# A change to a kernel

A Trainium2 kernel in raw Bass. Each change is traced through the code before it is run; then its result is given, and at the end why.

## The kernel

This version passes the check below.

~~~python
from contextlib import ExitStack
import concourse.bass as bass
from concourse import mybir
F32 = mybir.dt.float32
I32 = mybir.dt.int32
ALU = mybir.AluOpType
ACT = mybir.ActivationFunctionType
AX = mybir.AxisListType
P = 128
EPS = 1e-5
class Step:
    def __init__(self, count, n, base=0, unroll=1, turn=None):
        self.count, self.n, self.base, self.unroll, self.turn = count, n, base, unroll, turn
    def number(self, k=0):
        return self.n + k if self.turn is None else self.turn * self.unroll + (self.base + self.n + k)
    def least(self, k=0):
        return self.base + self.n + k
    def there(self, k=0):
        return self.turn is not None or 0 <= self.n + k < self.count
    def of(self, size, k=0):
        use, place = divmod(self.n + k, size)
        if self.turn is None:
            return use, place
        return self.turn * (self.unroll // size) + (self.base // size + use), place
    def do(self, stage, k=0, ring=2):
        if self.there(k):
            stage(*self.of(2, k), *(self.of(ring, k) if ring != 2 else ()))
def run(eng, count, loops, behind, body):
    done = 0
    for begin, end, unroll in loops:
        assert begin % unroll == 0 and end % unroll == 0
        for n in range(done, begin):
            body(Step(count, n))
        with eng.Fori(0, (end - begin) // unroll) as turn:
            turn = eng.snap(turn)
            for n in range(unroll):
                body(Step(count, n, begin, unroll, turn))
        done = end
    for n in range(done, count + behind):
        body(Step(count, n))
def gnn_layer(nc, x, src, dst, edge_attr, W1_f, b1_f, W2_f, b2_f, W1_r, b1_r, W2_r, b2_r, Wn1, bn1, Wn2, bn2, out):
    N, D = x.shape
    E = src.shape[0]
    M = W2_f.shape[1]
    assert D == 64 and M == P
    SRC, DST = 0, 1
    JT = 2
    KB = 2 * JT
    NT = -(-E // (P * JT)) * JT
    NB = NT // JT
    PAIRS = NB // 2
    TB = NT // 2
    TAIL = E - (NT - 1) * P
    RING = 4
    assert NB % 2 == 0 and 0 < TAIL < P and TB < P
    SPARE = N
    PAD = SPARE + KB * P
    ROWS = -(-(PAD + 2 * P) // P) * P
    ZC = (ROWS - N) * M // P
    G = 8
    WIN = G * P
    NW = -(-N // WIN)
    NRING = 4
    LASTP = (N - (NW - 1) * WIN) // G
    KEPT = NW // NRING
    MORE = 10
    MORE_FROM = KEPT - MORE
    assert NW % 2 == 0 and N % G == 0 and G * D == 2 * KB * D and 2 * KEPT <= PAIRS and 4 * KEPT <= NB
    table = nc.dram_tensor("table", (ROWS, M), F32, kind="Internal").ap()
    numbers = nc.dram_tensor("numbers", (2, NT * P), I32, kind="Internal").ap()
    behind_nodes = table[N:ROWS, :].rearrange("r m -> (r m)").rearrange("(p c) -> p c", p=P)
    with ExitStack() as ctx:
        def sb(name, shape, dt=F32):
            return ctx.enter_context(nc.sbuf_tensor(name, shape, dt))
        def sem(name):
            return ctx.enter_context(nc.semaphore(name))
        def sems(name):
            return [sem(f"{name}{s}") for s in range(2)]
        bank = [ctx.enter_context(nc.psum_tensor(f"bank{b}", [P, 512], F32)) for b in range(8)]
        ident = sb("ident", [P, P])
        earlier = sb("earlier", [P, KB * P])
        spare = sb("spare", [P, KB])
        eps = sb("eps", [P, 1])
        zeros = sb("zeros", [P, ZC])
        w1_ends = sb("w1_ends", [P, 2, M])
        w1_edge = sb("w1_edge", [D, 2, M])
        w2 = sb("w2", [P, 2, M])
        w2t = sb("w2t", [P, 2, M])
        w2n = sb("w2n", [P, 2, M])
        wn1_agg = sb("wn1_agg", [P, M])
        wn1_h = sb("wn1_h", [P, 2, M])
        wn2 = sb("wn2", [P, D])
        b1 = sb("b1", [P, 2])
        b2 = sb("b2", [P, 2])
        b2_wide = sb("b2_wide", [P, 2, P])
        b2n = sb("b2n", [P, KB, M])
        bn1_col = sb("bn1_col", [P, 1])
        bn2_col = sb("bn2_col", [P, 1])
        ends_int = sb("ends_int", [TB, 2, 2, P], I32)
        ends_row = sb("ends_row", [TB, 2, 2, P])
        ends_col = sb("ends_col", [P, NT, 2])
        def two(name, shape, dt=F32):
            return [sb(f"{name}{s}", [P] + shape, dt) for s in range(2)]
        edge_in = two("edge_in", [JT, D])
        others = two("others", [JT, 2, P], I32)
        ids = two("ids", [KB])
        gather_first = sb("gather_first", [P, NB * KB], I32)
        gather_at = [sb(f"gather_at{p}", [P, KB], I32) for p in range(RING)]
        got_even = sb("got_even", [P, PAIRS, KB * D])
        got_odd = [sb(f"got_odd{p}", [P, 1, KB * D]) for p in range(RING)]
        sums = two("sums", [KB])
        centred = two("centred", [KB, D])
        squares = two("squares", [KB, D])
        var = two("var", [KB])
        std = two("std", [KB])
        rstd = two("rstd", [KB])
        h_ends = two("h_ends", [KB, D])
        turned = two("turned", [JT * P])
        turned_edge = [sb(f"turned_edge{s}", [D, JT * P]) for s in range(2)]
        hidden = two("hidden", [2, JT * P])
        message = two("message", [KB, M])
        same = two("same", [KB, KB * P])
        junk = two("junk", [KB, KB * P], mybir.dt.bfloat16)
        before = two("before", [KB])
        to_spare = two("to_spare", [KB])
        moved = two("moved", [KB])
        scatter_at = two("scatter_at", [KB], I32)
        to_send = two("to_send", [KB, M])
        nx = [sb(f"nx{p}", [P, G, D]) for p in range(NRING)]
        ntab = [same[p // 2][:, :, :].rearrange("p a b -> p (a b)")[:, p % 2 * G * M:(p % 2 + 1) * G * M]
                for p in range(NRING)]
        all_sums = sb("all_sums", [P, NW, G])
        all_rstd = sb("all_rstd", [P, NW, G])
        ncentred = two("ncentred", [G, D])
        nsquares = two("nsquares", [G, D])
        nvar = two("nvar", [G])
        nstd = two("nstd", [G])
        nh = [sb(f"nh{p}", [P, G, D]) for p in range(NRING)]
        nxh = [sb(f"nxh{p}", [P, G, D]) for p in range(NRING - 1)]
        kept_more = sb("kept_more", [P, MORE, G * D])
        nturned = two("nturned", [G // 2 * P])
        nhidden = two("nhidden", [G * P])
        nout = two("nout", [G, D])
        s_params = sem("params_in")
        s_wn1h = sem("wn1_h_in")
        s_padded = sem("pad_numbers_written")
        s_ends = sem("ends_in")
        s_numbers = sem("numbers_stored")
        s_zeros = sem("zeros_made")
        s_table0 = sem("behind_nodes_zeroed")
        s_filled = sem("constants_filled")
        s_const = sem("constants_ready")
        s_rowf = sem("ends_as_float")
        s_b2wide = sem("b2_widened")
        s_setup_pe = sem("setup_products")
        s_setup_ev = sem("setup_copied")
        s_edge_in = sems("edge_in_")
        s_others = sems("others_in_")
        s_gat = [sem(f"gather_at_ready{p}") for p in range(RING)]
        s_got = [sem(f"rows_gathered{p}") for p in range(RING)]
        s_got_even = sem("even_rows_gathered")
        s_first = sem("gather_first_ready")
        s_sums = sems("sums_ready")
        s_centred = sems("centred_ready")
        s_squared = sems("squares_ready")
        s_var = sems("var_ready")
        s_std = sems("std_ready")
        s_rstd = sems("rstd_ready")
        s_h = sems("h_ends_ready")
        s_turn = sems("transposed")
        s_turned = sems("turned_ready")
        s_l1 = sems("layer1_done")
        s_hidden = sems("hidden_ready")
        s_l2 = sems("layer2_done")
        s_message = sems("message_ready")
        s_ids = sems("ids_ready")
        s_same = sems("same_ready")
        s_before = sems("before_counted")
        s_tospare = sems("to_spare_ready")
        s_moved = sems("moved_ready")
        s_sat = sems("scatter_at_ready")
        s_joined = sems("joined")
        s_send = sems("to_send_ready")
        s_added = sems("rows_added")
        s_gathers_begun = sem("gathers_begun")
        s_scatters_begun = sem("scatters_begun")
        b_x = [sem(f"b_x_in{p}") for p in range(NRING)]
        b_sums = sems("b_sums_ready")
        b_centred = sems("b_centred_ready")
        b_squared = sems("b_squares_ready")
        b_var = sems("b_var_ready")
        b_std = sems("b_std_ready")
        b_rstd = sems("b_rstd_ready")
        b_h = sems("b_h_ready")
        b_turn = sems("b_transposed")
        b_turned = sems("b_turned_ready")
        b_product = sems("b_product_done")
        b_rows = sems("b_rows_ready")
        b_stored = sems("b_rows_stored")
        e_means = sem("e_scaled_means_ready")
        e_x = [sem(f"e_x_in{p}") for p in range(NRING)]
        e_h = sems("e_h_ready")
        e_xh = sems("e_x_plus_h")
        e_stored = [sem(f"e_x_plus_h_stored{p}") for p in range(NRING - 1)]
        n_x = [sem(f"n_x_plus_h_in{p}") for p in range(NRING - 1)]
        n_tab = [sem(f"n_table_in{p}") for p in range(NRING)]
        n_turned = sems("n_table_transposed")
        n_hidden = sems("n_hidden_ready")
        n_l2 = sems("n_layer2_done")
        n_biased = sems("n_layer2_biased")
        n_back = sems("n_layer2_transposed")
        n_out = sems("n_out_ready")
        n_stored = sems("n_stored")
        N_PARAMS = 16
        block = ctx.enter_context(nc.Block())
        def first(i):
            return isinstance(i, int) and i == 0
        def in_ring(w, k):
            place = w.of(NRING, k)[1]
            return not (place == NRING - 1 or place == 1 and MORE_FROM <= w.least(k) // NRING < KEPT)
        def skipped(w, k):
            return MORE if w.of(NRING, k)[1] == 1 and w.least(k) // NRING >= KEPT else 0
        def kept_slot(w, k):
            turn, place = w.of(NRING, k)
            if place == 1:
                return kept_more[:, bass.ds(turn - MORE_FROM, 1), :].rearrange("p a (g d) -> p (a g) d", d=D)
            return got_even[:, bass.ds(2 * turn, 2), :].rearrange("p a (g d) -> p (a g) d", d=D)
        @block.sync
        def _(sp):
            def param(to, of):
                sp.dma_start(to, of).then_inc(s_params, 16)
            def set_up():
                for k in range(NRING):
                    Step(NW, 0).do(load_x_begin, k, ring=NRING)
                for half in range(2):
                    sp.dma_start(wn1_h[half * D:(half + 1) * D, half, :], Wn1[M:M + D, :]).then_inc(s_wn1h, 16)
                sp.wait_ge(s_padded, 2)
                full = TB * P
                rest = (TB - 1) * P
                for end, a in ((SRC, src), (DST, dst)):
                    sp.dma_start(ends_int[:, end, 0, :], a[0:full].rearrange("(t p) -> t p", p=P)).then_inc(s_ends, 16)
                    sp.dma_start(ends_int[0:TB - 1, end, 1, :],
                                 a[full:full + rest].rearrange("(t p) -> t p", p=P)).then_inc(s_ends, 16)
                    sp.dma_start(ends_int[TB - 1:TB, end, 1, 0:TAIL],
                                 a[full + rest:E].rearrange("(t p) -> t p", t=1)).then_inc(s_ends, 16)
                param(w2[:, 0, :], W2_r)
                param(w2[:, 1, :], W2_f)
                param(wn1_agg[:, :], Wn1[0:M, :])
                param(b2[:, 0:1], b2_r.rearrange("(p a) -> p a", a=1))
                param(b2[:, 1:2], b2_f.rearrange("(p a) -> p a", a=1))
                param(w1_ends[:, 1, :], W1_f[0:2 * D, :])
                param(w1_ends[0:D, 0, :], W1_r[D:2 * D, :])
                param(w1_ends[D:2 * D, 0, :], W1_r[0:D, :])
                param(w1_edge[:, 0, :], W1_r[2 * D:3 * D, :])
                param(w1_edge[:, 1, :], W1_f[2 * D:3 * D, :])
                param(b1[:, 0:1], b1_r.rearrange("(p a) -> p a", a=1))
                param(b1[:, 1:2], b1_f.rearrange("(p a) -> p a", a=1))
                param(wn2[:, :], Wn2)
                param(bn1_col[:, :], bn1.rearrange("(p a) -> p a", a=1))
                for k in range(NRING, 6):
                    Step(NW, 0).do(load_x_begin, k, ring=NRING)
                for half in range(2):
                    param(bn2_col[half * D:(half + 1) * D, :], bn2.rearrange("(p a) -> p a", a=1))
                sp.wait_ge(s_ends, 6 * 16)
                for end in (SRC, DST):
                    sp.dma_start(numbers[end, :].rearrange("(b t p) -> t b p", b=2, p=P),
                                 ends_int[:, end, :, :]).then_inc(s_numbers, 16)
            def load(i, s):
                last = isinstance(i, int) and i == PAIRS - 1 and s == 1
                first_edge = (2 * i + s) * (JT * P)
                if not first(i):
                    sp.wait_ge(s_turn[s], i)
                    sp.wait_ge(s_same[s], i)
                if last:
                    sp.dma_start(edge_in[s][:, 0, :],
                                 edge_attr[first_edge:first_edge + P, :]).then_inc(s_edge_in[s], 16)
                    sp.dma_start(edge_in[s][0:TAIL, 1, :], edge_attr[first_edge + P:E, :]).then_inc(s_edge_in[s], 16)
                else:
                    sp.dma_start(edge_in[s][:, :, :], edge_attr[bass.ds(first_edge, JT * P), :]
                                 .rearrange("(j p) d -> p j d", p=P)).then_inc(s_edge_in[s], 16)
                for end in (SRC, DST):
                    sp.dma_start(others[s][:, :, end, :],
                                 numbers[end:end + 1, bass.ds(first_edge, JT * P)]
                                 .rearrange("a (j p) -> a j p", p=P).to_broadcast([P, JT, P])
                                 ).then_inc(s_others[s], 16)
            def node_rows(a, i, s):
                return a[bass.ds((2 * i + s) * WIN, WIN), :].rearrange("(p g) d -> p (g d)", g=G)
            def is_last(i, s):
                return isinstance(i, int) and 2 * i + s == NW - 1
            def last_rows(a):
                return a[(NW - 1) * WIN:N, :].rearrange("(p g) d -> p (g d)", g=G)
            def load_window(a, i, s, to, landed):
                if is_last(i, s):
                    sp.dma_start(to[0:LASTP, :], last_rows(a)).then_inc(landed, 16)
                else:
                    sp.dma_start(to, node_rows(a, i, s)).then_inc(landed, 16)
            def store_window(a, i, s, of, stored):
                if is_last(i, s):
                    sp.dma_start(last_rows(a), of[0:LASTP, :]).then_inc(stored, 16)
                else:
                    sp.dma_start(node_rows(a, i, s), of).then_inc(stored, 16)
            def flat(a):
                return a[:, :, :].rearrange("p g d -> p (g d)")
            def load_x_begin(i, s, turn, place):
                if not first(turn):
                    sp.wait_ge(b_centred[s], i - 1)
                load_window(x, i, s, flat(nx[place]), b_x[place])
            def store_rows(i, s):
                sp.wait_ge(b_rows[s], 2 * (i + 1))
                store_window(table[0:N, :], i, s, nhidden[s][:, :], b_stored[s])
            def begin(w):
                w.do(load_x_begin, 6, ring=NRING)
                w.do(store_rows, -1)
                if w.least() == 3:
                    sp.wait_ge(s_numbers, 32)
                    load(0, 0)
                    load(0, 1)
                    sp.wait_ge(s_zeros, 1)
                    sp.dma_start(behind_nodes, zeros[:, :]).then_inc(s_table0, 16)
            set_up()
            run(sp, NW, [(4, 88, 4)], 1, begin)
            def load_x_edge(i, s, turn, place):
                if not first(turn):
                    sp.wait_ge(e_xh[s], i - 1)
                else:
                    sp.wait_ge(b_centred[s], NW // 2)
                load_window(x, i, s, flat(nx[place]), e_x[place])
            def store_xh(w, k):
                if not w.there(k) or not in_ring(w, k):
                    return
                i, s = w.of(2, k)
                sp.wait_ge(e_xh[s], i + 1)
                place = w.of(NRING, k)[1]
                store_window(out, i, s, flat(nxh[place]), e_stored[place])
            def batch(w):
                if w.least() >= 2:
                    w.do(load)
                w.do(load_x_edge, 2, ring=NRING)
                store_xh(w, -1)
            for k in range(2):
                Step(NW, 0).do(load_x_edge, k, ring=NRING)
            run(sp, NB, [(4, MORE_FROM * NRING, 4), (MORE_FROM * NRING, 92, 4)], 1, batch)
            def load_xh(w, k):
                if not w.there(k) or not in_ring(w, k):
                    return
                i, s = w.of(2, k)
                turn, place = w.of(NRING, k)
                if not first(turn):
                    sp.wait_ge(n_out[s], i - 1)
                load_window(out, i, s, flat(nx[place]), n_x[place])
            def load_table(i, s, turn, place):
                if not first(turn):
                    sp.wait_ge(n_turned[s], 2 * (i - 1))
                load_window(table[0:N, :], i, s, ntab[place], n_tab[place])
            def store(i, s):
                sp.wait_ge(n_out[s], i + 1)
                store_window(out, i, s, flat(nout[s]), n_stored[s])
            for place, turns in ((0, KEPT + 1), (1, KEPT + 1 - MORE), (2, KEPT)):
                sp.wait_ge(e_stored[place], 16 * turns)
            for s in range(2):
                sp.wait_ge(e_xh[s], NW // 2)
            for k in range(NRING):
                load_xh(Step(NW, 0), k)
            for s in range(2):
                sp.wait_ge(s_added[s], 16 * KB * PAIRS)
            for k in range(3):
                Step(NW, 0).do(load_table, k, ring=NRING)
            def window(w):
                w.do(load_table, 3, ring=NRING)
                w.do(store, -2)
                if w.least() >= 2:
                    load_xh(w, 2)
            split = (MORE_FROM - 1) * NRING
            run(sp, NW, [(4, split, NRING), (split, 92, NRING)], 2, window)
            for s in range(2):
                sp.wait_ge(n_stored[s], 16 * (NW // 2))
        @block.gpsimd
        def _(pool):
            for end in (SRC, DST):
                pool.iota(ends_int[:, end, :, :], pattern=[[0, 2], [1, P]], base=PAD + end * P,
                          channel_multiplier=0).then_inc(s_padded, 1)
            pool.iota(spare[:, :], pattern=[[P, KB]], base=SPARE, channel_multiplier=1,
                      allow_small_or_imprecise_dtypes=True).then_inc(s_const, 1)
            pool.memset(ident[:, :], 0.0).then_inc(s_filled, 1)
            pool.memset(earlier[:, :], 1.0).then_inc(s_filled, 1)
            pool.wait_ge(s_filled, 2)
            pool.affine_select(out=ident[:, :], in_=ident[:, :], compare_op=ALU.not_equal, fill=1.0, base=0,
                               pattern=[[-1, P]], channel_multiplier=1).then_inc(s_const, 1)
            tail = earlier[:, (KB - 1) * P:]
            pool.affine_select(out=tail, in_=tail, compare_op=ALU.is_gt, fill=0.0, base=0,
                               pattern=[[-1, P]], channel_multiplier=1).then_inc(s_const, 1)
            def gather(to, numbers, landed, tiles=range(KB)):
                for k in tiles:
                    pool.indirect_dma_start(to[:, k * D:(k + 1) * D], None, x,
                                            bass.IndirectOffsetOnAxis(ap=numbers[:, k:k + 1], axis=0)
                                            ).then_inc(landed, 16)
            def scatter(i, s):
                pool.wait_ge(s_sat[s], i + 1)
                pool.wait_ge(s_send[s], i + 1)
                if s == 1:
                    pool.wait_ge(s_added[0], 16 * KB * (i + 1))
                elif not first(i):
                    pool.wait_ge(s_added[1], 16 * KB * i)
                else:
                    pool.wait_ge(s_table0, 16)
                    for q in range(2):
                        pool.wait_ge(b_stored[q], 16 * (NW // 2))
                pool.sem_inc(s_scatters_begun, 1)
                for k in range(KB):
                    pool.indirect_dma_start(table, bass.IndirectOffsetOnAxis(ap=scatter_at[s][:, k:k + 1], axis=0),
                                            to_send[s][:, k, :], None, compute_op=ALU.add).then_inc(s_added[s], 16)
            def gather_odd(w):
                pair = w.of(2, 2 * RING)[0]
                turn, place = w.of(2 * RING, 2 * RING)
                place //= 2
                half = w.n % 2
                if half == 0:
                    pool.wait_ge(s_gat[place], turn)
                    pool.wait_ge(s_centred[1], pair - RING + 1)
                    pool.sem_inc(s_gathers_begun, 1)
                gather(got_odd[place][:, 0, :], gather_at[place], s_got[place],
                       range(half * JT, (half + 1) * JT))
            pool.wait_ge(s_first, 1)
            for i in range(PAIRS):
                if i < RING:
                    gather(got_odd[i][:, 0, :], gather_first[:, (2 * i + 1) * KB:(2 * i + 2) * KB], s_got[i])
                gather(got_even[:, i, :], gather_first[:, 2 * i * KB:(2 * i + 1) * KB], s_got_even)
            def batch(w):
                w.do(scatter)
                if w.there(2 * RING):
                    gather_odd(w)
            run(pool, NB, [(8, 88, 2 * RING)], 0, batch)
        @block.scalar
        def _(act):
            def square(i, s):
                act.wait_ge(s_centred[s], i + 1)
                if not first(i):
                    act.wait_ge(s_var[s], i)
                act.activation(squares[s][:, :, :], centred[s][:, :, :], ACT.Square,
                               scale=D ** -0.5).then_inc(s_squared[s], 1)
            def root(i, s):
                act.wait_ge(s_var[s], i + 1)
                act.activation(std[s][:, :], var[s][:, :], ACT.Sqrt, bias=eps[:, 0:1]).then_inc(s_std[s], 1)
            def copy_turned(i, s):
                act.wait_ge(s_turn[s], i + 1)
                if not first(i):
                    act.wait_ge(s_l1[s], i)
                act.copy(turned[s][:, :], bank[s][:, 0:JT * P]).then_inc(s_turned[s], 1)
                act.copy(turned_edge[s][:, :], bank[s][0:D, JT * P:2 * JT * P]).then_inc(s_turned[s], 1)
            def relu(i, s):
                act.wait_ge(s_l1[s], i + 1)
                if not first(i):
                    act.wait_ge(s_l2[s], i)
                for end in (SRC, DST):
                    act.activation(hidden[s][:, end, :], bank[2 + s][:, end * JT * P:(end + 1) * JT * P], ACT.Relu,
                                   bias=b1[:, end:end + 1]).then_inc(s_hidden[s], 1)
            def copy_sums(i, s):
                act.wait_ge(s_joined[s], i + 1)
                if not first(i):
                    act.wait_ge(s_added[s], 16 * KB * i)
                act.copy(to_send[s][:, :, :].rearrange("p k m -> p (k m)"), bank[6 + s][:, :]).then_inc(s_send[s], 1)
            def h_window(w, groups):
                if not w.there():
                    return
                i, s = w.of(2)
                turn, place = w.of(NRING)
                if groups[0] == 0:
                    act.wait_ge(e_x[place], 16 * (turn + 1))
                    if not first(i):
                        act.wait_ge(e_xh[s], i)
                at = bass.ds(w.number(), 1)
                for g in groups:
                    last = act.activation(nh[s][:, g, :], nx[place][:, g, :], ACT.Relu,
                                          bias=all_sums[:, at, g:g + 1].rearrange("p a g -> p (a g)"),
                                          scale=all_rstd[:, at, g:g + 1].rearrange("p a g -> p (a g)"))
                if groups[-1] == G - 1:
                    last.then_inc(e_h[s], 1)
            def batch(w):
                w.do(root)
                w.do(relu, -1)
                h_window(w, range(G // 2))
                w.do(square, 1)
                w.do(copy_sums, -2)
                w.do(copy_turned)
                h_window(w, range(G // 2, G))
            def square_begin(i, s):
                act.wait_ge(b_centred[s], i + 1)
                if not first(i):
                    act.wait_ge(b_var[s], i)
                act.activation(nsquares[s][:, :, :], ncentred[s][:, :, :], ACT.Square,
                               scale=D ** -0.5).then_inc(b_squared[s], 1)
            def root_begin(i, s):
                act.wait_ge(b_var[s], i + 1)
                act.activation(nstd[s][:, :], nvar[s][:, :], ACT.Sqrt, bias=eps[:, 0:1]).then_inc(b_std[s], 1)
            def copy_begin(i, s):
                act.wait_ge(b_turn[s], i + 1)
                if not first(i):
                    act.wait_ge(b_product[s], i)
                act.copy(nturned[s][:, :], bank[s][:, :]).then_inc(b_turned[s], 1)
            def copy_rows(half):
                def copy(i, s):
                    act.wait_ge(b_product[s], i + 1)
                    if not first(i):
                        act.wait_ge(b_stored[s], 16 * i)
                    act.copy(nhidden[s][:, half * 512:(half + 1) * 512], bank[2 + 2 * s + half][:, :]
                             ).then_inc(b_rows[s], 1)
                return copy
            def begin(w):
                w.do(root_begin, 2)
                w.do(square_begin, 3)
                w.do(copy_begin, 1)
                w.do(copy_rows(0), -1)
                w.do(copy_rows(1), -1)
            for k in range(3):
                Step(NW, 0).do(square_begin, k)
                if k < 2:
                    Step(NW, 0).do(root_begin, k)
                if k == 0:
                    copy_begin(0, 0)
            run(act, NW, [(4, 92, 4)], 1, begin)
            act.wait_ge(s_params, 16 * N_PARAMS)
            square(0, 0)
            act.wait_ge(e_means, 1)
            run(act, NB, [(4, 96, 4)], 2, batch)
            def relu_nodes(i, s):
                act.wait_ge(n_turned[s], 2 * (i + 1))
                if not first(i):
                    act.wait_ge(n_l2[s], i)
                for odd in range(2):
                    act.activation(nhidden[s][:, odd * 512:odd * 512 + 512], bank[2 + 2 * s + odd][:, :], ACT.Relu,
                                   bias=bn1_col[:, 0:1]).then_inc(n_hidden[s], 1)
            def add_bias(i, s):
                act.wait_ge(n_l2[s], i + 1)
                if not first(i):
                    act.wait_ge(n_back[s], i)
                act.activation(nturned[s][:, :], bank[s][:, :], ACT.Identity,
                               bias=bn2_col[:, 0:1]).then_inc(n_biased[s], 1)
            def window(w):
                w.do(relu_nodes)
                w.do(add_bias, -1)
            run(act, NW, [(4, 96, 4)], 1, window)
        @block.tensor
        def _(pe):
            pe.wait_ge(s_const, 6)
            pe.wait_ge(s_rowf, 1)
            for end in (SRC, DST):
                for b in range(2):
                    c = (2 * end + b) * TB
                    last = pe.transpose(bank[6][:, c:c + TB], ends_row[:, end, b, :], ident[0:TB, 0:TB])
            last.then_inc(s_setup_pe, 1)
            pe.wait_ge(s_wn1h, 32)
            def turn_weights():
                pe.wait_ge(s_params, 16 * N_PARAMS)
                for end in (SRC, DST):
                    last = pe.transpose(bank[7][:, end * M:(end + 1) * M], w2[:, end, :], ident[:, :])
                last.then_inc(s_setup_pe, 1)
            def weight_products():
                pe.wait_ge(s_setup_ev, 3)
                pe.wait_ge(s_b2wide, 2)
                for end in (SRC, DST):
                    pe.matmul(bank[6][:, end * M:(end + 1) * M], w2t[:, end, :], wn1_agg[:, :], start=True, stop=True)
                for end in (SRC, DST):
                    last = pe.matmul(bank[6][:, (2 + end) * M:(3 + end) * M], b2_wide[:, end, :], wn1_agg[:, :],
                                     start=True, stop=True)
                last.then_inc(s_setup_pe, 1)
            def turn_begin(i, s, turn, place):
                pe.wait_ge(b_h[s], i + 1)
                if not first(i):
                    pe.wait_ge(b_turned[s], i)
                for q in range(G // 2):
                    last = pe.transpose(bank[s][:, q * P:(q + 1) * P],
                                        nh[place][:, 2 * q:2 * q + 2, :].rearrange("p g d -> p (g d)"), ident[:, :])
                last.then_inc(b_turn[s], 1)
            def product(i, s):
                pe.wait_ge(b_turned[s], i + 1)
                if not first(i):
                    pe.wait_ge(b_rows[s], 2 * i)
                for q in range(G // 2):
                    half, c = divmod(q * 2 * M, 512)
                    last = pe.matmul(bank[2 + 2 * s + half][:, c:c + 2 * M], nturned[s][:, q * P:(q + 1) * P],
                                     wn1_h[:, :, :].rearrange("p a m -> p (a m)"), start=True, stop=True)
                last.then_inc(b_product[s], 1)
            def begin(w):
                w.do(turn_begin, 1, ring=NRING)
                w.do(product)
                if w.least() == 1:
                    turn_weights()
                if w.least() == 3:
                    weight_products()
            turn_begin(0, 0, 0, 0)
            run(pe, NW, [(4, 96, 4)], 0, begin)
            for s in range(2):
                pe.wait_ge(b_rows[s], NW)
                pe.wait_ge(b_turned[s], NW // 2)
            pe.wait_ge(s_setup_ev, 6)
            def turn(i, s):
                if not first(i):
                    pe.wait_ge(s_turned[s], 2 * i)
                if isinstance(i, int) and i == PAIRS - 1 and s == 1:
                    pe.wait_ge(s_edge_in[s], 16 * (i + 2))
                else:
                    pe.wait_ge(s_edge_in[s], 16 * (i + 1))
                pe.wait_ge(s_h[s], i + 1)
                for j in range(JT):
                    pe.transpose(bank[s][:, j * P:(j + 1) * P],
                                 h_ends[s][:, 2 * j:2 * j + 2, :].rearrange("p k d -> p (k d)"), ident[:, :])
                for j in range(JT):
                    last = pe.transpose(bank[s][0:D, (JT + j) * P:(JT + j + 1) * P], edge_in[s][:, j, :], ident[:, :])
                last.then_inc(s_turn[s], 1)
            def layer1(i, s):
                pe.wait_ge(s_turned[s], 2 * (i + 1))
                if not first(i):
                    pe.wait_ge(s_hidden[s], 2 * i)
                for end in (SRC, DST):
                    c = end * JT * P
                    pe.matmul(bank[2 + s][:, c:c + JT * P], w1_ends[:, end, :], turned[s][:, 0:JT * P],
                              start=True, stop=False)
                    last = pe.matmul(bank[2 + s][:, c:c + JT * P], w1_edge[:, end, :], turned_edge[s][:, :],
                                     start=False, stop=True)
                last.then_inc(s_l1[s], 1)
            def layer2(i, s):
                if not first(i):
                    pe.wait_ge(s_message[s], i)
                for end in (SRC, DST):
                    pe.wait_ge(s_hidden[s], 2 * i + 1 + end)
                    for j in range(JT):
                        k = 2 * j + end
                        last = pe.matmul(bank[4 + s][:, k * M:(k + 1) * M], hidden[s][:, end, j * P:(j + 1) * P],
                                         w2n[:, end, :], start=True, stop=True)
                last.then_inc(s_l2[s], 1)
            def join(i, s):
                pe.wait_ge(s_message[s], i + 1)
                pe.wait_ge(s_same[s], i + 1)
                if not first(i):
                    pe.wait_ge(s_send[s], i)
                for k in range(KB):
                    for o in range(k, KB):
                        last = pe.matmul(bank[6 + s][:, k * M:(k + 1) * M], same[s][:, o, k * P:(k + 1) * P],
                                         message[s][:, o, :], start=(o == k), stop=(o == KB - 1))
                last.then_inc(s_joined[s], 1)
            def batch(w):
                w.do(join, -2)
                w.do(turn)
                w.do(layer2, -1)
                w.do(layer1)
            run(pe, NB, [(4, 96, 2)], 2, batch)
            for s in range(2):
                pe.wait_ge(s_send[s], PAIRS)
                pe.wait_ge(s_message[s], PAIRS)
                pe.wait_ge(s_turned[s], 2 * PAIRS)
            def turn_table(i, s, turn, place):
                pe.wait_ge(n_tab[place], 16 * (turn + 1))
                if not first(i):
                    pe.wait_ge(n_hidden[s], 2 * i)
                for odd in range(2):
                    for q in range(G // 2):
                        g = 2 * q + odd
                        last = pe.transpose(bank[2 + 2 * s + odd][:, q * P:(q + 1) * P],
                                            ntab[place][:, g * M:(g + 1) * M], ident[:, :])
                    last.then_inc(n_turned[s], 1)
            def layer2_nodes(i, s):
                if not first(i):
                    pe.wait_ge(n_biased[s], i)
                pe.wait_ge(n_hidden[s], 2 * (i + 1))
                for c in range(0, 512, 256):
                    for odd in range(2):
                        last = pe.matmul(bank[s][odd * D:(odd + 1) * D, c:c + 256], wn2[:, :],
                                         nhidden[s][:, odd * 512 + c:odd * 512 + c + 256], start=True, stop=True)
                last.then_inc(n_l2[s], 1)
            def turn_back(i, s):
                pe.wait_ge(n_biased[s], i + 1)
                if not first(i):
                    pe.wait_ge(n_out[s], i)
                for q in range(G // 2):
                    last = pe.transpose(bank[6 + s][:, q * P:(q + 1) * P], nturned[s][:, q * P:(q + 1) * P], ident[:, :])
                last.then_inc(n_back[s], 1)
            def window(w):
                w.do(turn_table, ring=NRING)
                w.do(turn_back, -2)
                w.do(layer2_nodes, -1)
            run(pe, NW, [(4, 96, 4)], 2, window)
        @block.vector
        def _(dve):
            dve.memset(eps[:, :], EPS).then_inc(s_const, 1)
            dve.memset(wn1_h[0:D, 1, :], 0.0).then_inc(s_const, 1)
            dve.memset(wn1_h[D:2 * D, 0, :], 0.0).then_inc(s_const, 1)
            def edge_columns():
                dve.memset(zeros[:, :], 0.0).then_inc(s_zeros, 1)
                dve.wait_ge(s_ends, 6 * 16)
                dve.tensor_copy(ends_row[:, :, :, :], ends_int[:, :, :, :]).then_inc(s_rowf, 1)
                dve.wait_ge(s_setup_pe, 1)
                for end in (SRC, DST):
                    dve.tensor_copy(ends_col[:, :, end], bank[6][:, 2 * end * TB:(2 * end + 2) * TB]
                                    ).then_inc(s_setup_ev, 1)
                dve.wait_ge(s_setup_ev, 2)
                dve.tensor_scalar(gather_first[:, :], ends[:, 0:NB * KB], float(N - 1), None, ALU.min
                                  ).then_inc(s_first, 1)
            def copy_turned_weights():
                dve.wait_ge(s_params, 16 * N_PARAMS)
                for end in (SRC, DST):
                    dve.tensor_copy(b2_wide[:, end, :], b2[:, end:end + 1].to_broadcast([P, P])).then_inc(s_b2wide, 1)
                dve.wait_ge(s_setup_pe, 2)
                dve.tensor_copy(w2t[:, :, :].rearrange("p a m -> p (a m)"), bank[7][:, 0:2 * M]).then_inc(s_setup_ev, 1)
            def copy_weight_products():
                dve.wait_ge(s_setup_pe, 3)
                dve.tensor_copy(w2n[:, :, :].rearrange("p a m -> p (a m)"), bank[6][:, 0:2 * M]).then_inc(s_setup_ev, 1)
                for j in range(JT):
                    dve.tensor_copy(b2n[:, 2 * j:2 * j + 2, :].rearrange("p a m -> p (a m)"),
                                    bank[6][:, 2 * M:4 * M]).then_inc(s_setup_ev, 1)
            ends = ends_col[:, :, :].rearrange("p t e -> p (t e)")
            def gather_rows(w):
                place = w.of(2 * RING, 2 * RING)[1] // 2
                dve.tensor_copy(gather_at[place][:, :], gather_first[:, bass.ds(w.number(2 * RING + 1) * KB, KB)]
                                ).then_inc(s_gat[place], 1)
            def centre(w, k):
                i, s = w.of(2, k)
                if s == 0:
                    rows = got_even[:, bass.ds(i, 1), :]
                else:
                    turn, place = w.of(2 * RING, k)
                    rows = got_odd[place // 2][:, :, :]
                    dve.wait_ge(s_got[place // 2], 16 * KB * (turn + 1))
                rows = rows.rearrange("p a (k d) -> p (a k) d", d=D)
                if not first(i):
                    dve.wait_ge(s_h[s], i)
                dve.tensor_reduce(sums[s][:, :], rows, AX.X, ALU.add).then_inc(s_sums[s], 1)
                dve.wait_ge(s_sums[s], i + 1)
                dve.scalar_tensor_tensor(out=centred[s][:, :, :], in0=sums[s][:, :].to_broadcast([P, KB, D]),
                                         scalar=-1.0 / D, in1=rows, op0=ALU.mult, op1=ALU.add
                                         ).then_inc(s_centred[s], 1)
            def match(i, s):
                if not first(i):
                    dve.wait_ge(s_sat[s], i)
                dve.tensor_copy(ids[s][:, :], ends[:, bass.ds((2 * i + s) * KB, KB)]).then_inc(s_ids[s], 1)
                dve.wait_ge(s_ids[s], i + 1)
                dve.wait_ge(s_others[s], 32 * (i + 1))
                if not first(i):
                    dve.wait_ge(s_joined[s], i)
                row = others[s][:, :, :, :].rearrange("p j e q -> p (j e q)")
                for o in range(KB):
                    w = (o + 1) * P
                    last = dve.tensor_scalar(same[s][:, o, 0:w], row[:, 0:w], ids[s][:, o:o + 1], None, ALU.is_equal)
                last.then_inc(s_same[s], 1)
            def variance(i, s):
                dve.wait_ge(s_squared[s], i + 1)
                dve.tensor_reduce(var[s][:, :], squares[s][:, :, :], AX.X, ALU.add).then_inc(s_var[s], 1)
            def targets(i, s):
                dve.wait_ge(s_same[s], i + 1)
                for k in range(KB):
                    w = (k + 1) * P
                    last = dve.tensor_tensor_reduce(junk[s][:, k, 0:w], same[s][:, k, 0:w], earlier[:, KB * P - w:],
                                                    1.0, 0.0, ALU.mult, ALU.add, before[s][:, k:k + 1])
                last.then_inc(s_before[s], 1)
                dve.tensor_tensor(to_spare[s][:, :], spare[:, :], ids[s][:, :], ALU.subtract).then_inc(s_tospare[s], 1)
                dve.wait_ge(s_before[s], i + 1)
                dve.wait_ge(s_tospare[s], i + 1)
                dve.scalar_tensor_tensor(out=moved[s][:, :], in0=before[s][:, :], scalar=1.0, in1=to_spare[s][:, :],
                                         op0=ALU.min, op1=ALU.mult).then_inc(s_moved[s], 1)
            def aim(i, s):
                dve.wait_ge(s_moved[s], i + 1)
                if not first(i):
                    dve.wait_ge(s_added[s], 16 * KB * i)
                dve.tensor_tensor(scatter_at[s][:, :], moved[s][:, :], ids[s][:, :], ALU.add).then_inc(s_sat[s], 1)
            def messages(i, s):
                dve.wait_ge(s_l2[s], i + 1)
                if not first(i):
                    dve.wait_ge(s_joined[s], i)
                dve.tensor_tensor(message[s][:, :, :].rearrange("p k m -> p (k m)"), bank[4 + s][:, :],
                                  b2n[:, :, :].rearrange("p k m -> p (k m)"), ALU.add).then_inc(s_message[s], 1)
            def normal(i, s):
                dve.wait_ge(s_std[s], i + 1)
                dve.reciprocal(rstd[s][:, :], std[s][:, :]).then_inc(s_rstd[s], 1)
                dve.wait_ge(s_rstd[s], i + 1)
                if not first(i):
                    dve.wait_ge(s_turn[s], i)
                dve.scalar_tensor_tensor(out=h_ends[s][:, :, :], in0=centred[s][:, :, :], scalar=0.0,
                                         in1=rstd[s][:, :].to_broadcast([P, KB, D]), op0=ALU.max, op1=ALU.mult
                                         ).then_inc(s_h[s], 1)
            def batch(w):
                w.do(variance)
                w.do(aim, -2)
                if w.there(1):
                    centre(w, 1)
                w.do(match, -1)
                w.do(normal)
                if w.n % 2 == 0 and w.there(2 * RING):
                    gather_rows(w)
                w.do(targets, -1)
                w.do(messages, -1)
                add_h(w, -1)
            def add_h(w, k):
                if not w.there(k):
                    return
                i, s = w.of(2, k)
                turn, place = w.of(NRING, k)
                dve.wait_ge(e_h[s], i + 1)
                if not in_ring(w, k):
                    to = kept_slot(w, k)
                else:
                    to = nxh[place][:, :, :]
                    if not first(turn):
                        dve.wait_ge(e_stored[place], 16 * (turn - skipped(w, k)))
                dve.tensor_tensor(to, nx[place][:, :, :], nh[s][:, :, :], ALU.add).then_inc(e_xh[s], 1)
            def of_window(a, i, s):
                return a[:, bass.ds(2 * i + s, 1), :].rearrange("p a g -> p (a g)")
            def sum_begin(i, s, turn, place):
                dve.wait_ge(b_x[place], 16 * (turn + 1))
                dve.tensor_reduce(of_window(all_sums, i, s), nx[place][:, :, :], AX.X, ALU.add).then_inc(b_sums[s], 1)
            def centre_begin(i, s, turn, place):
                dve.wait_ge(b_sums[s], i + 1)
                if not first(i):
                    dve.wait_ge(b_h[s], i)
                of_all = of_window(all_sums, i, s)
                dve.scalar_tensor_tensor(out=ncentred[s][:, :, :], in0=of_all.to_broadcast([P, G, D]),
                                         scalar=-1.0 / D, in1=nx[place][:, :, :], op0=ALU.mult, op1=ALU.add
                                         ).then_inc(b_centred[s], 1)
            def variance_begin(i, s):
                dve.wait_ge(b_squared[s], i + 1)
                dve.tensor_reduce(nvar[s][:, :], nsquares[s][:, :, :], AX.X, ALU.add).then_inc(b_var[s], 1)
            def invert_begin(i, s):
                dve.wait_ge(b_std[s], i + 1)
                dve.reciprocal(of_window(all_rstd, i, s), nstd[s][:, :]).then_inc(b_rstd[s], 1)
            def normal_begin(i, s, turn, place):
                dve.wait_ge(b_rstd[s], i + 1)
                of_all = of_window(all_rstd, i, s)
                if not first(turn):
                    dve.wait_ge(b_turn[s], i - 1)
                dve.scalar_tensor_tensor(out=nh[place][:, :, :], in0=ncentred[s][:, :, :], scalar=0.0,
                                         in1=of_all.to_broadcast([P, G, D]), op0=ALU.max, op1=ALU.mult
                                         ).then_inc(b_h[s], 1)
            def begin(w):
                w.do(sum_begin, 3, ring=NRING)
                w.do(variance_begin, 2)
                w.do(centre_begin, 3, ring=NRING)
                w.do(invert_begin, 2)
                w.do(normal_begin, 2, ring=NRING)
                if w.least() == 2:
                    copy_turned_weights()
                if w.least() == 92:
                    copy_weight_products()
            for k in range(3):
                if k == 1:
                    edge_columns()
                Step(NW, 0).do(sum_begin, k, ring=NRING)
                Step(NW, 0).do(centre_begin, k, ring=NRING)
                if k < 2:
                    Step(NW, 0).do(variance_begin, k)
                    Step(NW, 0).do(invert_begin, k)
                    Step(NW, 0).do(normal_begin, k, ring=NRING)
            run(dve, NW, [(4, 92, 4)], 0, begin)
            dve.wait_ge(s_setup_ev, 6)
            dve.wait_ge(s_const, 6)
            dve.wait_ge(s_got_even, 16 * KB * PAIRS)
            for s in range(2):
                dve.wait_ge(b_rstd[s], NW // 2)
            dve.scalar_tensor_tensor(out=all_sums[:, :, :], in0=all_sums[:, :, :], scalar=-1.0 / D,
                                     in1=all_rstd[:, :, :], op0=ALU.mult, op1=ALU.mult).then_inc(e_means, 1)
            centre(Step(NB, 0), 0)
            run(dve, NB, [(8, MORE_FROM * NRING, 2 * RING), (MORE_FROM * NRING, 88, 2 * RING)], 2, batch)
            def output(w, k):
                if not w.there(k):
                    return
                i, s = w.of(2, k)
                turn, place = w.of(NRING, k)
                if in_ring(w, k):
                    dve.wait_ge(n_x[place], 16 * (turn + 1 - skipped(w, k)))
                    xh = nx[place][:, :, :]
                else:
                    xh = kept_slot(w, k)
                dve.wait_ge(n_back[s], i + 1)
                if not first(i):
                    dve.wait_ge(n_stored[s], 16 * i)
                dve.tensor_tensor(nout[s][:, :, :], bank[6 + s][:, :].rearrange("p (g d) -> p g d", d=D), xh, ALU.add
                                  ).then_inc(n_out[s], 1)
            run(dve, NW, [(4, MORE_FROM * NRING, NRING), (MORE_FROM * NRING, 96, NRING)], 2,
                lambda w: output(w, -2))
_INS = ['x', 'src', 'dst', 'edge_attr_64', 'L0_gnn_W1_f', 'L0_gnn_b1_f', 'L0_gnn_W2_f', 'L0_gnn_b2_f',
        'L0_gnn_W1_r', 'L0_gnn_b1_r', 'L0_gnn_W2_r', 'L0_gnn_b2_r', 'L0_gnn_Wn1', 'L0_gnn_bn1', 'L0_gnn_Wn2',
        'L0_gnn_bn2']
def kernel(**inputs):
    import numpy as _np
    import concourse.bacc as _bacc
    from concourse import mybir as _mybir
    from concourse.bass_utils import run_bass_kernel_spmd as _run
    nc = _bacc.Bacc("TRN2", target_bir_lowering=False, num_devices=1)
    arrays, args = {}, []
    for name in _INS:
        a = _np.ascontiguousarray(inputs[name])
        arrays[f"in_{name}"] = a
        args.append(nc.dram_tensor(f"in_{name}", a.shape, _mybir.dt.from_np(a.dtype), kind="ExternalInput").ap())
    out = nc.dram_tensor("out_x", inputs["x"].shape, _mybir.dt.float32, kind="ExternalOutput").ap()
    gnn_layer(nc, *args, out)
    r = _run(nc, [arrays], core_ids=[0])
    return r.results[0]["out_x"]
~~~

## The check

Each version is built for the chip and then run in the instruction-level simulator with its race detector on. The run must end, and the outputs must be finite and agree with the reference within bounds. A version can fail by a data race, a semaphore race, a deadlock, NaN or inf, wrong values, a read of memory that it has not written, or a refusal by the build. The simulator fills memory that was never written with NaN and refuses most reads of bytes that still belong to an earlier tile. The race detector takes semaphore waits and drains, with what follows from them, as order. Queue order serves between TensorE's matmuls and transposes, except in the row-tile case below; on another engine it does not order a compute instruction's write after an earlier compute instruction's read, whatever the distance. It also counts as data races, when nothing orders them, two engines on one PSUM bank and 32-partition quadrant, reads included; two matmuls from different row tiles of one tiling mode into one bank and quadrant; and two Pool instructions in which different Q7 cores both read or both write the same 16 partitions, the cores being counted from each operand's start partition. A wait on an engine's compute instruction covers its earlier compute instructions. Most reads of SBUF or PSUM bytes last written under another tensor's name are refused, padding included.

## Change 1, to the kernel above

~~~diff
--- before.py
+++ after.py
@@ -52,6 +52,7 @@
     TB = NT // 2
     TAIL = E - (NT - 1) * P
     RING = 4
+    FLIGHT = 3
     assert NB % 2 == 0 and 0 < TAIL < P and TB < P
     SPARE = N
     PAD = SPARE + KB * P
@@ -158,7 +159,7 @@
         s_others = sems("others_in_")
         s_gat = [sem(f"gather_at_ready{p}") for p in range(RING)]
         s_got = [sem(f"rows_gathered{p}") for p in range(RING)]
-        s_got_even = sem("even_rows_gathered")
+        s_got_even = [sem(f"even_rows_gathered{p}") for p in range(FLIGHT)]
         s_first = sem("gather_first_ready")
         s_sums = sems("sums_ready")
         s_centred = sems("centred_ready")
@@ -421,10 +422,18 @@
                 gather(got_odd[place][:, 0, :], gather_at[place], s_got[place],
                        range(half * JT, (half + 1) * JT))
             pool.wait_ge(s_first, 1)
+            begun = 0
             for i in range(PAIRS):
                 if i < RING:
                     gather(got_odd[i][:, 0, :], gather_first[:, (2 * i + 1) * KB:(2 * i + 2) * KB], s_got[i])
-                gather(got_even[:, i, :], gather_first[:, 2 * i * KB:(2 * i + 1) * KB], s_got_even)
+                for k in range(KB):
+                    flown, lane = divmod(begun, FLIGHT)
+                    if flown:
+                        pool.wait_ge(s_got_even[lane], 16 * flown)
+                        pool.sem_inc(s_gathers_begun, 1)
+                    gather(got_even[:, i, :], gather_first[:, 2 * i * KB:(2 * i + 1) * KB], s_got_even[lane],
+                           [k])
+                    begun += 1
             def batch(w):
                 w.do(scatter)
                 if w.there(2 * RING):
@@ -850,7 +859,8 @@
             run(dve, NW, [(4, 92, 4)], 0, begin)
             dve.wait_ge(s_setup_ev, 6)
             dve.wait_ge(s_const, 6)
-            dve.wait_ge(s_got_even, 16 * KB * PAIRS)
+            for lane in range(FLIGHT):
+                dve.wait_ge(s_got_even[lane], 16 * len(range(lane, KB * PAIRS, FLIGHT)))
             for s in range(2):
                 dve.wait_ge(b_rstd[s], NW // 2)
             dve.scalar_tensor_tensor(out=all_sums[:, :, :], in0=all_sums[:, :, :], scalar=-1.0 / D,
~~~

### Trace

1. Hunks in order. (a) `FLIGHT = 3` is a Python constant. (b) `s_got_even` turns from one semaphore into a list of three. (c) In the gpsimd program, the gathers into `got_even` are issued tile by tile on lanes 0, 1, 2 in rotation, with a wait on the lane and a `sem_inc(s_gathers_begun, 1)` before each reuse. (d) The vector program replaces one wait on the total by three waits, one per lane. No buffer, bank, pool tag or shape changes.

2. Sizes. N and E are not printed, so a consistent set is taken from the assertions and loop bounds. `NW % 2 == 0`, `4 * KEPT <= NB`, and loops reaching 96 with heads and tails fit NW = 98, KEPT = 24, NB = 98, PAIRS = 49, KB = 4. The argument below does not depend on the exact values: it uses the same expression KB * PAIRS on both sides. Here that is 196 gathers.

3. Are all uses of the old name converted? `s_got_even` appears at the declaration, in the gpsimd gather loop and in the vector wait. All three are in the diff. `centre` for s == 0 reads `got_even[:, bass.ds(i, 1), :]` with no wait of its own, so it rests wholly on the vector waits in hunk (d). No line is left applying `wait_ge` to a list.

4. Is there room for two more semaphores? Counted from the declarations: 13 singles up to `s_setup_ev`; 4 for `s_edge_in` and `s_others`; 8 for `s_gat` and `s_got`; then `s_got_even` and `s_first`, making 27. Twenty-two pairs from `s_sums` to `s_added` give 71, and the two "begun" ones 73. `b_x` adds 4 and twelve pairs 24, giving 101. `e_means`, `e_x`, `e_h`, `e_xh`, `e_stored` add 12, giving 113. `n_x`, `n_tab` and seven pairs add 21, giving 134. The new total is 136. The Trainium skill's overview gives 256 per NeuronCore, so there is room even with a reserve.

5. First trips of hunk (c). i = 0: `got_odd[0]` gets its four gathers on `s_got[0]` as before. Then begun = 0, 1, 2 give flown = 0 on lanes 0, 1, 2, with no wait. begun = 3 gives (1, 0): wait lane 0 >= 16, increment `s_gathers_begun`, gather tile 3 of pair 0 on lane 0. i = 1: four odd gathers, then begun = 4 gives (1, 1), waiting lane 1 >= 16; begun = 5 gives (1, 2); begun = 6 gives (2, 0), waiting lane 0 >= 32.

6. A middle trip: i = 24, k = 0, begun = 96 gives (32, 0), so lane 0 must reach 512. Lane 0 has by then had begun = 0, 3, ..., 93, which is 32 gathers, exactly 512. The last: begun = 195 gives (65, 0), waiting 1040; gathers 0, 3, ..., 192 are 65 in number. Each wait asks for exactly what has been issued on its lane.

7. Can a lane's wait be met by the wrong increments? The DMA page of the Trainium skill warns that two DMAs in flight on one semaphore let a later one's early engine completions fill an earlier one's count. Here the next gather of a lane is issued only after `pool.wait_ge(s_got_even[lane], 16 * flown)`, so one DMA at most is in flight per lane. 16 * flown is met only when every increment of all flown gathers is in. The order is by semaphore and not by queue, so no semaphore race arises on the lanes.

8. Does the vector wait ask for a reachable total? `len(range(0, 196, 3))` = 66, `len(range(1, 196, 3))` = 65, `len(range(2, 196, 3))` = 65, summing to 196. The targets are 1056, 1040, 1040. Lane 0 is issued at flown = 0..65, which is 66 gathers; lanes 1 and 2 at 0..64, which is 65. The counts agree, and the wait covers every gather of every lane. Were PAIRS 48, each lane would have 64, again equal on both sides.

9. Can the new blocking on Pool close a cycle? Each lane wait needs only an earlier gather to land. That gather needs x, an input, and `gather_first`, guarded by `pool.wait_ge(s_first, 1)`. `s_first` comes from `edge_columns`, which needs `s_ends`, `s_setup_pe` and, through the tensor program's `pe.wait_ge(s_const, 6)`, the Pool constants that stand ahead of the gathers in program order, as well as three Vector memsets issued before `edge_columns`. Nothing there waits on a Pool instruction after the gathers begin. Scatters come after the loop, and the vector waits need only the loop. No cycle forms.

10. Is any access newly unordered? Each `got_even[:, i, k*D:(k+1)*D]` has one gather, so writes are disjoint. Later reads in `centre` and later writes by `add_h` through `kept_slot` are on Vector, after the three waits. `gather_first` is written once and only read by the gathers and `gather_rows`. The odd gathers keep `s_got[p]`; `centre` waits 16 * KB * (turn + 1) on it, and a reuse waits on `s_centred[1]`. That code is untouched.

11. `s_gathers_begun`: the added increments number 193 and are issued by Pool, as are the older ones in `gather_odd`. No line waits on it, so the higher value breaks nothing. `pool.sem_inc` is the call already present in `scatter`.

12. Index and Python checks. `gather(..., [k])` uses `tiles` as an iterable, slicing `to[:, k*D:(k+1)*D]` and `numbers[:, k:k+1]`, the same operands as before, each [P, 1] int32 offsets. `begun`, `flown` and `lane` are plain ints in an unrolled Python loop; `begun` is changed in the function body itself and not in a closure. `FLIGHT` is defined before the declaration that uses it.

13. Weighing. The change only throttles the even gathers to three in flight and splits the completion count. The riskiest access is the Vector read of `got_even` in `centre`, closed by `dve.wait_ge(s_got_even[lane], 16 * len(range(lane, KB * PAIRS, FLIGHT)))` over all lanes. No fault was found; the version is expected to pass, probably slower in its opening stretch if at all.

Verdict before the run: it passes the check (chance of passing: 95 in 100).

### Result

The version passed the check.

## Why change 1 passed

A near version failed with a semaphore race:

~~~text
SemaphoreRace: Pool (I-932) waits for semaphore $125 even_rows_gathered >= 16, which can be met by Pool (I-924) (incremented it to 16) and also by Pool (I-930) (incremented it to 48): on hardware the wait may pass after either.
~~~

From that version to this one:

~~~diff
--- before.py
+++ after.py
@@ -160,5 +160,5 @@
         s_gat = [sem(f"gather_at_ready{p}") for p in range(RING)]
         s_got = [sem(f"rows_gathered{p}") for p in range(RING)]
-        s_got_even = sem("even_rows_gathered")
+        s_got_even = [sem(f"even_rows_gathered{p}") for p in range(FLIGHT)]
         s_first = sem("gather_first_ready")
         s_sums = sems("sums_ready")
@@ -428,8 +428,10 @@
                     gather(got_odd[i][:, 0, :], gather_first[:, (2 * i + 1) * KB:(2 * i + 2) * KB], s_got[i])
                 for k in range(KB):
-                    if begun >= FLIGHT:
-                        pool.wait_ge(s_got_even, 16 * (begun - FLIGHT + 1))
+                    flown, lane = divmod(begun, FLIGHT)
+                    if flown:
+                        pool.wait_ge(s_got_even[lane], 16 * flown)
                         pool.sem_inc(s_gathers_begun, 1)
-                    gather(got_even[:, i, :], gather_first[:, 2 * i * KB:(2 * i + 1) * KB], s_got_even, [k])
+                    gather(got_even[:, i, :], gather_first[:, 2 * i * KB:(2 * i + 1) * KB], s_got_even[lane],
+                           [k])
                     begun += 1
             def batch(w):
@@ -858,5 +860,6 @@
             dve.wait_ge(s_setup_ev, 6)
             dve.wait_ge(s_const, 6)
-            dve.wait_ge(s_got_even, 16 * KB * PAIRS)
+            for lane in range(FLIGHT):
+                dve.wait_ge(s_got_even[lane], 16 * len(range(lane, KB * PAIRS, FLIGHT)))
             for s in range(2):
                 dve.wait_ge(b_rstd[s], NW // 2)
~~~

The easiest place to break is the wait that Pool performs while other even gathers are still landing. The near version kept one semaphore and waited `16 * (begun - FLIGHT + 1)`. At begun = 3 that is 16, with gathers 0, 1 and 2 all issued, so the count can reach 48. The message shows exactly this: the wait for 16 "can be met by Pool (I-924)" and also by I-930, which brought it to 48. Likely these are the first and third gathers.

The rule comes from the message, and the Trainium skill's DMA page gives the same: DMAs in flight on one semaphore can fill each other's counts, so where a wait counts only some of them and the rest are ordered neither after that wait nor after the counted increments, each in-flight slot needs its own.

`flown, lane = divmod(begun, FLIGHT)` with `pool.wait_ge(s_got_even[lane], 16 * flown)` supplies that. Each lane is waited up to everything issued on it before its next gather, so only one gather per lane is in flight and only complete arrival meets the wait. The last lane wait is 16 * 65 = 1040 after 65 gathers on lane 0, taking 49 pairs.

The passing kernel's single semaphore was safe because its only wait was for the full total, `16 * KB * PAIRS`. The Vector waits here keep that form per lane, 1056, 1040 and 1040, so `centre` reads landed rows. What a chip does was not run.

The trace in hindsight. The forecast was right. Step 7 decided it, with the counts of steps 5, 6 and 8: one gather in flight per lane, and each wait equal to what was issued on it.

Recounted: 134 + 2 = 136 semaphores; 196 gathers; lanes of 66, 65 and 65; 193 added increments, from 196 - 3.

Step 2 inferred NW = NB = 98 because N and E are not printed; steps 6, 8 and 11 use the resulting sizes, but step 8's agreement holds for any PAIRS. The run settles the doubts about reachable counts, a cycle through `s_first`, and the semaphore race, in the simulator only.

To carry over. When a change throttles DMAs with waits on partial counts, check that every increment a wait does not count is ordered after that wait or after the increments it counts, as one DMA in flight per semaphore ensures here, and that the reader's final wait equals all that was issued on each semaphore.
